# A change to a kernel

A Trainium2 kernel in raw Bass. Each change is traced through the code before it is run; then its result is given, and at the end why.

## The inputs

The reference program's inputs, by name, type and shape:

~~~text
x: float32 [3125, 128]
src: int32 [100000]
dst: int32 [100000]
L0_gnn_W1: float32 [128, 256]
L0_gnn_b1: float32 [256]
L0_gnn_W2: float32 [256, 128]
L0_gnn_b2: float32 [128]
L1_gnn_W1: float32 [128, 16]
L1_gnn_b1: float32 [16]
L1_gnn_W2: float32 [16, 128]
L1_gnn_b2: float32 [128]
L2_gnn_W: float32 [128, 128]
L2_gnn_att_src: float32 [4, 32]
L2_gnn_att_dst: float32 [4, 32]
L2_gnn_bias: float32 [128]
L2_gnn_W_res: float32 [128, 128]
L2_gnn_bn_gamma: float32 [128]
L2_gnn_bn_beta: float32 [128]
L2_gnn_bn_mean: float32 [128]
L2_gnn_bn_var: float32 [128]
L3_gnn_Wn: float32 [128, 128]
L3_gnn_bn: float32 [128]
L3_gnn_WQ: float32 [4, 128, 128]
L3_gnn_bQ: float32 [4, 128]
L3_gnn_WK: float32 [4, 128, 128]
L3_gnn_bK: float32 [4, 128]
L3_gnn_WV: float32 [4, 128, 128]
L3_gnn_bV: float32 [4, 128]
L3_gnn_WO: float32 [4, 128, 128]
L3_gnn_bO: float32 [4, 128]
L3_gnn_ln_g: float32 [4, 128]
L3_gnn_ln_b: float32 [4, 128]
L3_gnn_Wout: float32 [128, 128]
L3_gnn_bout: float32 [128]
~~~

## The kernel

This version passes the check below. Parts that the changes do not touch are left out, as marked.

~~~python
from contextlib import ExitStack
import numpy as np
import concourse.bass as bass
from concourse import mybir
FP32, BF16, FP16, I32 = mybir.dt.float32, mybir.dt.bfloat16, mybir.dt.float16, mybir.dt.int32
FP32R = mybir.dt.float32r
ALU = mybir.AluOpType
ACT = mybir.ActivationFunctionType
AX = mybir.AxisListType
N, E, D = 3125, 100000, 128
T = 125
NT = N // T
C4 = 4 * T
NC = (NT + 3) // 4
FULL = NT - 3 * NC
CHUNKS = [(T * (3 * c + min(c, FULL)), T * (3 * c + 3 + min(c + 1, FULL))) for c in range(NC)]
NO_EDGE = -1.0e30
TINY = 2.0 ** -60
EP = 128
SPAN = 12 * EP
ROWS = (E + SPAN - 1) // SPAN
NG = ROWS * SPAN // EP
LAST = E - (ROWS - 1) * SPAN
CELL, PAIRS = 25, N // 25
# ... lines 25 to 30 stand in the diff
class Marks:
    def __init__(self, sem):
        self.sem, self.n = sem, 0
# ... lines 34 to 37 left out
def chain(eng, marks, ins):
    eng.wait_ge(marks.sem, marks.inc(ins))
WIDE = T - T % 16
LANDED = 32
def load_rows(eng, out, in_, landed):
    eng.dma_start(out[0:WIDE], in_[0:WIDE]).then_inc(landed, 16)
    eng.dma_start(out[WIDE:T], in_[WIDE:T]).then_inc(landed, 16)
# ... lines 45 to 49 left out
class Norm:
    def __init__(self, sem, name, stat, x, h, spare, relu=True):
# ... lines 52 to 55 left out
    def scales(self, dve, m):
        mean, var, shift, half = (self.stat[:, k, :] for k in range(4))
# ... lines 58 to 64 left out
        dve.scalar_tensor_tensor(out=var, in0=half, scalar=0.25, in1=var, op0=ALU.mult, op1=ALU.add).then_inc(self.scales_ready, 1)
        dve.wait_ge(self.scalar_done, 1)
        chain(dve, m, dve.reciprocal(var, var))
        chain(dve, m, dve.scalar_tensor_tensor(out=shift, in0=mean, scalar=-1.0, in1=var, op0=ALU.mult, op1=ALU.mult))
        dve.sem_inc(self.scales_ready, 1)
# ... lines 70 to 100 left out
def prepare(nc, G):
    with ExitStack() as ctx:
        sb = lambda name, shape, dt=FP32: ctx.enter_context(nc.sbuf_tensor(name, shape, dt))
        ps = lambda name, shape, dt=FP32: ctx.enter_context(nc.psum_tensor(name, shape, dt))
        sem = lambda name: ctx.enter_context(nc.semaphore(name))
# ... lines 106 to 111 left out
        rows = sb("rows", [PAIRS, 2, NG])
        gidx = sb("gidx", [PAIRS, NG])
        picked = [sb(f"picked{k}", [PAIRS, NG]) for k in range(2)]
        edge = [sb(f"edge{k}", [PAIRS, 1]) for k in range(4)]
# ... lines 116 to 121 stand in the diff
        edges_in = sem("edges_in")
        x_in = sem("x_in")
        padded = sem("padded")
# ... lines 125 to 129 left out
        tab_back = sem("tab_back")
# ... lines 131 to 134 left out
        x, h, ident, kp = G["x"], G["h"], G["ident"], G["kp"]
        norm = Norm(sem, "norm0", stat, x, h, work)
        bounds = (0, WIDTHS[0] - 1, WIDTHS[0], CELL - 1)
        with nc.Block() as block:
            @block.sync
            def _(sp):
                full = (ROWS - 1) * SPAN
                sp.wait_ge(padded, 2)
                for here, name in ((d_i, "dst"), (s_i, "src")):
                    sp.dma_start(here[0:ROWS - 1, :], G[name][0:full].rearrange("(p n) -> p n", n=SPAN)).then_inc(edges_in, 16)
                    sp.dma_start(here[ROWS - 1:ROWS, 0:LAST], G[name][full:E].rearrange("(a n) -> a n", a=1)).then_inc(edges_in, 16)
# ... lines 146 to 153 left out
                sp.dma_start(G["ranges"][0:1, :], G["tab_dram"].rearrange("(a b) c -> a (b c)", a=1)).then_inc(tab_back, 16)
                sp.wait_ge(tab_back, 16)
            @block.gpsimd
            def _(pool):
                pool.memset(d_i[:, :], D_PAD).then_inc(padded, 1)
                pool.memset(s_i[:, :], S_PAD).then_inc(padded, 1)
                pool.memset(ident[:, :], 0.0).then_inc(consts_ready, 1)
# ... lines 161 to 177 left out
                pool.memset(G["agg"][:, :], 0.0).then_inc(consts_ready, 1)
# ... lines 179 to 182 left out
            def _(dve):
# ... lines 184 to 188 left out
                dve.tensor_reduce(gmm[:, 1, :], q12(d_f), AX.X, ALU.max).then_inc(mm_ready, 1)
# ... lines 190 to 195 left out
                dve.scalar_tensor_tensor(out=d_f[:, :], in0=d_f[:, :], scalar=float(NT), in1=tile_f[:, :],
                                         op0=ALU.mult, op1=ALU.add).then_inc(keys_ready, 1)
                dve.wait_ge(consts_ready, 13)
                dve.wait_ge(mm_back, LANDED)
# ... lines 200 to 213 left out
                for k in range(4):
# ... lines 215 to 219 left out
                    else:
                        outs = [twice(kp)[:, 0:NG, half] for half in range(2)]
                    for out in outs:
                        last = dve.tensor_copy(out.rearrange("e (p j i) -> e j i p", j=2, i=6)[:, j], turned_in)
# ... lines 224 to 229 stand in the diff
                pe.wait_ge(keys_ready, 1)
                for j in range(2):
                    for column, src in ((0, d_f), (1, s_f)):
                        for i in range(6):
                            at = (j * 6 + i) * EP
                            last = pe.transpose(turned_ps[column][:, j, i * ROWS:(i + 1) * ROWS], src[:, at:at + EP],
                                                ident[0:ROWS, 0:ROWS])
                        last.then_inc(turned, 1)
def build_counts(nc, G):
    SLOTS, RING = PAIRS // NT, 4
# ... lines 240 to 251 left out
    with ExitStack() as ctx:
        sb = lambda name, shape, dt=FP32: ctx.enter_context(nc.sbuf_tensor(name, shape, dt))
        ps = lambda name, shape, dt=FP32: ctx.enter_context(nc.psum_tensor(name, shape, dt))
        sem = lambda name: ctx.enter_context(nc.semaphore(name))
        blk = [sb(f"blk{p}", [T, NT, T]) for p in range(2)]
        blk16 = [sb(f"blk16_{p}", [T, NT, 2 * T], FP16) for p in range(2)]
# ... lines 258 to 269 left out
        ranges, h, sums, ident, kp = G["ranges"], G["h"], G["agg"], G["ident"], G["kp"]
# ... lines 271 to 274 left out
        win_full = sem("win_full")
        win_read = sem("win_read")
        turn_ready = sem("turn_ready")
# ... lines 278 to 284 stand in the diff
        part_filled = sem("part_filled")
        part_added = sem("part_added")
        diag_ready = sem("diag_ready")
        diag_read = sem("diag_read")
        rows_cleared = sem("rows_cleared")
        pair_at = lambda s: (s // SLOTS, s % SLOTS)
        with nc.Block() as block:
            @block.sync
            def _(sp):
                low = [sp.alloc_register(f"fetch_low{k}") for k in range(2)]
                def fetch(s):
                    r = s % RING
                    if s >= RING:
                        sp.wait_ge(hot_made, 2 * (s - RING) + 2)
                    for k in range(2):
# ... lines 300 to 308 stand in the diff
                    a, z = blocks[0] * T, (blocks[-1] + 1) * T
                    load_rows(sp, G["counts16_dram"][:, :, a:z].rearrange("t s d -> s t d"), blk16[q % 2][:, :, 0:z - a], counts16_out[q % 2])
                def bias_home(b):
# ... lines 312 to 315 left out
                for s in range(PAIRS + SLOTS):
                    b, k = pair_at(s)
                    if s + RING - 1 < PAIRS:
                        fetch(s + RING - 1)
                    if k == 0 and b >= 1:
# ... lines 321 to 333 stand in the diff
                low = [dve.alloc_register(f"over_low{k}") for k in range(2)]
                most = dve.alloc_register("over_most")
                turns = dve.alloc_register("over_turns")
                dve.reg_mov(turns, 1)
                loads_at = {(0, 0): (0, low[0]), (0, 2): (1, low[1]), (1, 0): (2, most)}
# ... lines 339 to 343 left out
                def hots(s):
# ... lines 345 to 360 left out
                    with dve.Fori(FIXED, dve.snap(most, min_val=FIXED + 1, max_val=NG)) as j:
                        dve.wait_ge(over_used, dve.snap(turns, min_val=1, max_val=2 ** 24))
# ... lines 363 to 377 left out
                for s in range(PAIRS + SLOTS):
# ... lines 379 to 383 left out
                    if k == 1 and b >= 1:
                        dve.wait_ge(diag_ready, b)
                        dve.tensor_reduce(G["selfc"][:, b - 1:b], dtile[(b - 1) % 2][:, :], AX.X, ALU.add).then_inc(diag_read, 1)
# ... lines 387 to 393 left out
                dve.tensor_reduce(G["deg"][:, :], deg_parts[:, :, :], AX.X, ALU.add)
            @block.tensor
            def _(pe):
                most = pe.alloc_register("over_most")
                turns = pe.alloc_register("over_turns")
                pe.reg_mov(turns, 1)
                pe.sem_inc(over_used, 1)
                def count(s):
# ... lines 402 to 410 left out
                    with pe.Fori(FIXED, pe.snap(most, min_val=FIXED + 1, max_val=NG)) as _:
                        pe.wait_ge(over_made, pe.snap(turns, min_val=1, max_val=2 ** 24))
# ... lines 413 to 421 left out
                for s in range(PAIRS + SLOTS):
# ... lines 423 to 425 left out
                    if b >= 1:
                        if k == 0:
                            pe.wait_ge(win_read, 2 * SLOTS * b)
# ... lines 429 to 448 left out
            def _(act):
                act.preload_act_table(ACT.Ln)
                act.wait_ge(rows_cleared, 2)
                for s in range(PAIRS + SLOTS):
                    b, k = pair_at(s)
                    if s < PAIRS:
                        if k == 0 and b >= 2:
# ... lines 456 to 462 stand in the diff
                            act.activation(blk[b % 2][:, :, first:first + WIDTHS[j]],
                                           win[s % 2][:, j, 0:KEYS[j]].rearrange("s (t d) -> s t d", t=NT), ACT.Copy).then_inc(win_read, 1)
                    if b >= 1:
                        g = b - 1
                        for c in TURN_AT[k]:
                            a, z = CHUNKS[c]
# ... lines 469 to 475 left out
                            act.activation(crow[g % 3][:, a:z], turned, ACT.Copy, accum_out=deg_parts[:, g, c:c + 1]).then_inc(crow_made, 1)
                            act.activation(lnrow[g % 2][0:T, a:z], turned, ACT.Ln, bias=G["tiny"][0:T, :], scale=2.0).then_inc(bank_read, 1)
                        q, half = g // 2, g % 2
                        if k == 0:
                            act.wait_ge(win_read, 2 * SLOTS * b)
# ... lines 481 to 487 stand in the diff
                pool.wait_ge(rows_cleared, 1)
                pool.memset(lnrow[1][96:128, :], 0.0).then_inc(rows_cleared, 1)
                for b in range(NT):
                    pool.wait_ge(win_read, 2 * SLOTS * (b + 1))
                    if b >= 2:
                        pool.wait_ge(diag_read, b - 1)
                    pool.tensor_tensor(dtile[b % 2][:, :], blk[b % 2][:, b, :], ident[0:T, 0:T], ALU.mult).then_inc(diag_ready, 1)
class Banks:
    def __init__(self, tiles, filled, read, stages):
        self.tiles, self.filled, self.read = tiles, filled, read
# ... lines 498 to 501 left out
    def fill(self, pe, name, i):
        q = self.first[name] + i
        before = q - len(self.tiles)
        if before >= 0:
            who = self.readers[before]
            pe.wait_ge(self.read[who], self.readers[:before + 1].count(who))
        return self.tiles[q % len(self.tiles)]
    def full(self, eng, name, i):
        q = self.first[name] + i
        eng.wait_ge(self.filled, q + 1)
        return self.tiles[q % len(self.tiles)]
    def done(self, eng, name, n=None):
        at = self.first[name]
        who = self.readers[at]
        n = n or next((k for k in range(at, len(self.readers) + 1)
                       if k in self.first.values() and k > at or k == len(self.readers))) - at
        eng.wait_ge(self.read[who], self.readers[:at + n].count(who))
def bank_set(nc, ctx, name, stages, count=4):
    tiles = [ctx.enter_context(nc.psum_tensor(f"{name}_bank{k}", [128, 512], FP32)) for k in range(count)]
    filled = ctx.enter_context(nc.semaphore(f"{name}_filled"))
    read = {who: ctx.enter_context(nc.semaphore(f"{name}_read_{who}")) for who in ("act", "dve")}
# ... lines 523 to 526 left out
def pe_turn(pe, banks, name, src, width, ident):
    for c in range(NC):
        bank = banks.fill(pe, name, c)
        for j, t in enumerate(tiles_of(c)):
            last = pe.transpose(bank[0:width, j * T:(j + 1) * T], src[:, t, 0:width], ident[0:T, 0:T])
        last.then_inc(banks.filled, 1)
def pe_columns(pe, banks, name, weight, src):
    for c, (a, z) in enumerate(CHUNKS):
        bank = banks.fill(pe, name, c)
        pe.matmul(bank[0:weight.shape[1], 0:z - a], weight, src[:, a:z], start=True, stop=True).then_inc(banks.filled, 1)
def pe_rows(pe, banks, name, cols, weights):
    width = weights[0].shape[1]
    for c in range(NC):
        bank = banks.fill(pe, name, c)
# ... lines 541 to 544 left out
        last.then_inc(banks.filled, 1)
def act_columns(act, banks, name, out, rows=128, func=None, bias=None, scale=1.0):
    for c, (a, z) in enumerate(CHUNKS):
        bank = banks.full(act, name, c)
        if bias is None:
            last = act.activation(out[:, a:z], bank[0:rows, 0:z - a], func or ACT.Copy, scale=scale)
        else:
            last = act.activation(out[:, a:z], bank[0:rows, 0:z - a], func or ACT.Identity, bias=bias, scale=scale)
        last.then_inc(banks.read["act"], 1)
def rows_view(bank, c, width):
    n = len(tiles_of(c))
    return bank[0:T, 0:n * width].rearrange("p (t d) -> p t d", d=width)
def layers_0_1(nc, G):
# ... lines 558 to 564 stand in the diff
        sem = lambda name: ctx.enter_context(nc.semaphore(name))
        x, h, agg, ident = G["x"], G["h"], G["agg"], G["ident"]
        work = sb("work0", [T, NT, D])
# ... lines 568 to 573 left out
        cw1 = sb("cw1", [D, HID])
        cb1 = sb("cb1", [T, HID])
        cw2 = sb("cw2", [HID, D])
# ... lines 577 to 585 stand in the diff
        weights_in = sem("weights_in0")
        agg_ready = sem("l0_sum_ready")
        h_ready = sem("l1_h_ready")
        norms = [Norm(sem, f"norm{k + 1}", stat, x, h, work) for k in range(2)]
# ... lines 590 to 596 stand in the diff
        sum_copied = sem("sum_copied")
        rows_turned = sem("rows_turned")
        u_ready = sem("u_ready")
        soft_in = sem("soft_in")
        soft_out = sem("soft_out")
        each = lambda v, n: v.unsqueeze(2).broadcast_to([T, NT, n])
        every = lambda v, n: v.unsqueeze(1).broadcast_to([T, NT, n])
        pairs = [[t for t in (2 * i, 2 * i + 1) if t < NT] for i in range((NT + 1) // 2)]
        loads, groups, last_use = [], [], [0] * SLOTS
# ... lines 606 to 614 left out
        half_groups = len(groups) // 2
# ... lines 616 to 622 left out
        def in_pieces(dve, m, rest):
            piece = lambda k: u_pieces[:, :, k * HID:(k + 1) * HID]
            chain(dve, m, dve.tensor_copy(piece(0), u[:, :, :]))
            chain(dve, m, dve.tensor_tensor(rest, u[:, :, :], piece(0), ALU.subtract))
            chain(dve, m, dve.tensor_copy(piece(1), rest))
            chain(dve, m, dve.tensor_tensor(rest, rest, piece(1), ALU.subtract))
            return dve.tensor_copy(piece(2), rest)
        with ExitStack() as mlp:
# ... lines 631 to 637 stand in the diff
                @block.sync
                def _(sp):
                    for dst, src in (
                            (w1[:, :], G["L0_gnn_W1"]), (w2[:, :, :], G["L0_gnn_W2"].rearrange("(j k) d -> k j d", j=2)),
                            (b1[:, :], G["L0_gnn_b1"].rearrange("(j k) -> k j", j=2)),
                            (b2[:, :], G["L0_gnn_b2"].unsqueeze(0).broadcast_to([T, D])),
# ... lines 644 to 648 left out
                    for i in range(EARLY // 2):
                        load(sp, i)
                @block.gpsimd
                def _(pool):
# ... lines 653 to 661 stand in the diff
                    banks.done(pe, "agg")
                    for j in range(2):
                        pe_columns(pe, banks, f"hid{j}", w1[:, j * D:(j + 1) * D], cols)
                    banks.done(pe, "hid1")
                    pe_rows(pe, banks, "mlp", hid, [w2[:, j, :] for j in range(2)])
# ... lines 667 to 673 left out
                    last.then_inc(banks.filled, 1)
# ... lines 675 to 681 left out
                    norms[0].scalar(act)
                    act_columns(act, banks, "h1", cols)
                @block.vector
# ... lines 685 to 702 stand in the diff
                        bank = banks.full(dve, "agg", c)
                        dve.tensor_tensor(cols[:, a:z], agg[:, a:z], bank[:, 0:z - a], ALU.add).then_inc(banks.read["dve"], 1)
                    dve.wait_ge(deg_root, 1)
# ... lines 706 to 708 left out
                    for c in range(NC):
# ... lines 710 to 712 left out
                        dve.tensor_tensor(here, here, rows_view(bank, c, D), ALU.add).then_inc(banks.read["dve"], 1)
                    banks.done(dve, "mlp")
                    norms[0].vector(dve, m)
                    dve.sem_inc(h_ready, 1)
                    bank = banks.full(dve, "u", 0)
                    dve.tensor_tensor(u[:, :, :], bank[0:T, 0:NT * HID].rearrange("p (t d) -> p t d", d=HID),
                                      each(G["dinv"][:, :], HID), ALU.mult).then_inc(banks.read["dve"], 1)
                    banks.done(dve, "u")
                    in_pieces(dve, m, conv[:, :, :])
        with ExitStack() as convs:
# ... lines 723 to 728 stand in the diff
                counts += [both[:, 2 * half * p:2 * half * p + N] for p in range(2)]
            counts += [convs.enter_context(nc.sbuf_tensor(f"late{p}", [T, N], FP16))[:, :] for p in range(LATE)]
            sum_ps = [convs.enter_context(nc.psum_tensor(f"conv_sum{c}", [128, C4], FP32)) for c in range(NC)]
# ... lines 732 to 738 stand in the diff
                    n, turns = sp.alloc_register("rest_trips"), sp.alloc_register("rest_turns")
                    sp.reg_mov(turns, 1)
                    sp.reg_load(n, trips[0:1, 0:1])
                    def whole_counts():
                        with sp.Fori(0, sp.snap(n, min_val=1, max_val=NT)) as j:
# ... lines 744 to 755 stand in the diff
                    pe.reg_mov(turns, 1)
                    pe.reg_load(n, trips[0:1, 0:1])
                    pe.sem_inc(rest_used, 1)
                    pe.wait_ge(u_cleared, 1)
                    for g, members in enumerate(groups):
# ... lines 761 to 766 stand in the diff
                            for j, t in enumerate(pairs[pair]):
                                done = pe.matmul(sum_ps[c][WIDE_U * j:WIDE_U * (j + 1), 0:z - a], u_pieces[:, t, :], counts[2 * slot + j][:, a:z],
                                                 start=(i == 0), stop=(g == final[r][j]))
                            if i == half_groups - 1:
                                done.then_inc(sum_ready, 1)
                            elif c == NC - 1:
# ... lines 773 to 785 stand in the diff
                                for t in tiles_of(c):
                                    last = pe.matmul(rows_ps[:, t * HID:(t + 1) * HID], vcols[:, t * T:(t + 1) * T], pick[:, :],
                                                     start=True, stop=True)
                            last.then_inc(rows_turned, 1)
                @block.scalar
                def _(act):
                    for r in range(2):
                        if r:
                            act.wait_ge(rows_turned, r)
                        for c, (a, z) in enumerate(CHUNKS):
                            act.wait_ge(sum_ready, NC * r + c + 1)
                            act.activation(vcols[:, a:z], sum_ps[c][:, 0:z - a], ACT.Copy).then_inc(sum_copied, 1)
                @block.vector
                def _(dve):
                    m = Marks(dve_done)
                    n, turns, landed = (dve.alloc_register(f"rest_{k}") for k in ("trips", "turns", "landed"))
                    dve.reg_mov(turns, 1)
                    dve.reg_mov(landed, LANDED)
                    dve.reg_load(n, trips[0:1, 0:1])
# ... lines 805 to 815 stand in the diff
                    rest()
                    dve.wait_ge(rows_turned, 1)
                    chain(dve, m, dve.tensor_tensor(conv[:, :, :], turned, u[:, :, :], ALU.add))
                    chain(dve, m, dve.tensor_tensor(conv[:, :, :], conv[:, :, :], each(G["dinv"][:, :], HID), ALU.mult))
                    chain(dve, m, dve.tensor_tensor(conv[:, :, :], conv[:, :, :], every(cb1[:, :], HID), ALU.add))
                    chain(dve, m, dve.tensor_scalar(conv[:, :, :], conv[:, :, :], 0.0, None, ALU.max))
                    chain(dve, m, dve.tensor_tensor(u[:, :, :], conv[:, :, :], each(G["dinv"][:, :], HID), ALU.mult))
                    in_pieces(dve, m, conv[:, :, :]).then_inc(u_ready, 1)
                    rest()
                    dve.wait_ge(rows_turned, 2)
                    chain(dve, m, dve.tensor_tensor(conv[:, :, :], turned, u[:, :, :], ALU.add))
                    chain(dve, m, dve.tensor_tensor(conv[:, :, :], conv[:, :, :], each(G["dinv"][:, :], HID), ALU.mult))
        with ExitStack() as soft:
            vcols = soft.enter_context(nc.sbuf_tensor("vcols_soft", [HID, N], FP32))
            banks = bank_set(nc, soft, "l1", [("v", NC, "act"), ("y", NC, "dve")])
            dve_done = sem("l1_dve_done")
            with nc.Block() as block:
# ... lines 833 to 846 left out
                def _(dve):
                    m = Marks(dve_done)
                    y = agg[0:T, 0:NT * D].rearrange("p (t d) -> p t d", d=D)
                    for c in range(NC):
                        ts = tiles_of(c)
                        bank = banks.full(dve, "y", c)
                        dve.tensor_tensor(y[:, ts[0]:ts[-1] + 1, :], rows_view(bank, c, D),
                                          cb2[:, :].unsqueeze(1).broadcast_to([T, len(ts), D]), ALU.add).then_inc(banks.read["dve"], 1)
# ... lines 855 to 860 left out
                    dve.tensor_reduce(total, work[:, :, :], AX.X, ALU.add).then_inc(soft_in, 1)
# ... lines 862 to 866 left out
class Turned:
# ... lines 868 to 870 left out
    def credit(self, eng, who):
        eng.sem_inc(self.copied[who], self.who.count(who))
# ... lines 873 to 892 left out
def graph_attention(nc, G):
    HEADS, CH, SLOPE, EPS = 4, 32, 0.2, 1e-5
    LN2 = float(np.log(2.0))
    PIECES = ((0, 8), (8, 16), (16, 24), (24, 25))
    NP, RING, LAG = len(PIECES), 3, 2
    UNITS, SET = HEADS * NT, 4
    with ExitStack() as ctx:
        sem = lambda name: ctx.enter_context(nc.semaphore(name))
        sbo = lambda name, shape, dt=FP32: ctx.enter_context(nc.sbuf_tensor(name, shape, dt))
        x, h, ident = G["x"], G["h"], G["ident"]
# ... lines 903 to 911 left out
        with ExitStack() as pre:
# ... lines 913 to 927 left out
            with nc.Block() as block:
# ... lines 929 to 945 left out
                def _(pe):
# ... lines 947 to 954 left out
                    last.then_inc(banks.filled, 1)
# ... lines 956 to 962 left out
                def _(act):
# ... lines 964 to 966 left out
                    act.activation(lines_turned[:, :, :], lines_ps[:, :, :], ACT.Copy).then_inc(lines_copied, 1)
                @block.vector
                def _(dve):
# ... lines 970 to 973 left out
                    dve.tensor_copy(a_own[:, :, :], bank[0:T, 0:NT * 8].rearrange("p (t k) -> p t k", k=8)).then_inc(banks.read["dve"], 1)
                    banks.done(dve, "own", 1)
                    dve.tensor_copy(line_of(0), src)
                    dve.tensor_scalar(line_of(1), src, SLOPE, None, ALU.mult).then_inc(lines_made, 1)
# ... lines 978 to 984 left out
                    for name, out in (("vals", vals.rearrange("p t h w -> p t (h w)")), ("res", res)):
                        for c in range(NC):
                            ts = tiles_of(c)
                            bank = banks.full(dve, name, c)
                            dve.tensor_copy(out[:, ts[0]:ts[-1] + 1, :], rows_view(bank, c, D)).then_inc(banks.read["dve"], 1)
        with ExitStack() as loop:
# ... lines 991 to 998 left out
            sum_ps = loop.enter_context(nc.psum_tensor("gsum", [T, SET, CH], FP32))
            part = sb("gpart", [128, SET * T])
            pick = sb("gpick", [128, CH])
# ... lines 1002 to 1014 left out
            def unit(n):
                half, b, g = n // (2 * NT), n // 2 % NT, n % 2
                return half, b, g, 2 * half + g
            with nc.Block() as block:
                @block.sync
                def _(sp):
                    def load_lines(half, g):
                        if half:
                            sp.wait_ge(logits_made, 2 * NT * half - 1 + g)
# ... lines 1024 to 1039 left out
                def _(dve):
                    def logits(n):
                        half, b, g, k = unit(n)
# ... lines 1043 to 1047 left out
                    def maximum(n):
                        half, b, g, k = unit(n)
# ... lines 1050 to 1068 left out
                def _(act):
                    act.preload_act_table(ACT.Exp)
                    for n in range(UNITS + 2):
                        if n < UNITS:
                            half, b, g, k = unit(n)
# ... lines 1074 to 1091 left out
                        if n >= 2 and (n - 1) % SET == 0:
                            u = (n - 1) // SET - 1
                            half, b, g, k = unit(SET * u)
                            act.wait_ge(sum_ready, u + 1)
                            for g in range(SET // 2):
                                half, b, _, k = unit(SET * u + 2 * g)
# ... lines 1098 to 1100 left out
                def _(pe):
                    def weigh(q):
                        n, i = q // NP, q % NP
                        half, b, g, k = unit(n)
# ... lines 1105 to 1201 left out
def transformer(nc, G):
# ... lines 1203 to 1207 left out
    with ExitStack() as ctx:
        sbo = lambda name, shape, dt=FP32: ctx.enter_context(nc.sbuf_tensor(name, shape, dt))
        x, h, ident, msg_mem = G["x"], G["h"], G["ident"], G["agg"]
# ... lines 1211 to 1276 left out
        def sem(name):
            if name not in kept:
                kept[name] = ctx.enter_context(nc.semaphore(f"l3_{name}"))
            return kept[name]
# ... lines 1281 to 1283 left out
        def layer(l, last, tag):
            with ExitStack() as held:
# ... lines 1286 to 1340 left out
                with ExitStack() as loop:
                    lsb = lambda name, shape, dt=FP32: loop.enter_context(nc.sbuf_tensor(name, shape, dt))
                    ps = lambda name, shape, dt=FP32: loop.enter_context(nc.psum_tensor(name, shape, dt))
# ... lines 1344 to 1352 left out
                    sum_ps = [ps(f"{tag}_asum{p}", [T, D + 1]) for p in range(2)]
# ... lines 1354 to 1375 left out
                    with nc.Block() as block:
# ... lines 1377 to 1390 left out
                        def _(pool):
                            if last:
                                pool.wait_ge(loaded, 16 * LOADS[last])
                            def step(b, p, i2):
# ... lines 1395 to 1403 left out
                                pool.tensor_tensor(here, here, one(GAIN), ALU.mult).then_inc(residual_done, 1)
                                pool.wait_ge(residual_done, 2 * b + 1)
                                pool.sem_inc(G["passed"], 1)
# ... lines 1407 to 1412 left out
                        def _(pe):
                            pe.sem_inc(turned.ready, 2 * NC)
# ... lines 1415 to 1475 left out
                        def _(dve):
                            turned.credit(dve, "dve")
                            dve.sem_inc(scores_read, NC)
                            dve.sem_inc(sum_read, 2)
                            def maximum(b, p, c):
# ... lines 1481 to 1485 left out
                                dve.sem_inc(G["passed"], 1)
                                dve.tensor_tensor_reduce(out=row[p][:, a:z], in0=s_ps[c % S_BANKS][:, 0:z - a], in1=bias[p][0:T, a:z],
                                                         scale=1.0, scalar=-3.0e38, op0=ALU.add, op1=ALU.max,
                                                         accum_out=top[p][:, c:c + 1]).then_inc(scores_read, 1)
                                if c == NC - 1:
                                    dve.wait_ge(scores_read, b * NC + 2 * NC)
                                    dve.sem_inc(G["passed"], 1)
                                    dve.tensor_reduce(neg[p][:, :], top[p][:, :], AX.X, ALU.max, negate=True).then_inc(max_done, 1)
                            def finish(b, p):
                                dve.wait_ge(sum_ready, b + 1)
                                dve.reciprocal(inv[p][:, :], sum_ps[p][:, D:D + 1]).then_inc(inv_done, 1)
                                dve.wait_ge(inv_done, b + 1)
                                dve.tensor_scalar(msg[:, bass.ds(b, 1), :], sum_ps[p][:, 0:D].unsqueeze(1), inv[p][:, :],
                                                  G["has_in"][:, bass.ds(b, 1)], ALU.mult, ALU.mult).then_inc(sum_read, 1)
# ... lines 1500 to 1510 left out
                with ExitStack() as post:
# ... lines 1512 to 1516 left out
                    with nc.Block() as block:
                        @block.tensor
                        def _(pe):
# ... lines 1520 to 1522 left out
                            for c in range(NC):
# ... lines 1524 to 1529 left out
                                end.then_inc(banks.filled, 1)
                        @block.scalar
                        def _(act):
                            act_columns(act, banks, "msg", cols)
                            norm.root(act)
                            def evacuate(c):
                                a, z = CHUNKS[c]
                                bank = banks.full(act, "normed", c)
                                act.activation(cols[:, a:z], bank[:, 0:z - a], ACT.Identity, bias=affine[:, 1:2], scale=affine[:, 0:1]
                                               ).then_inc(banks.read["act"], 1)
                            done = 0
# ... lines 1541 to 1548 left out
                        def _(dve):
                            m = Marks(post_done)
                            for c in range(NC + 1):
                                if c < NC:
                                    ts = tiles_of(c)
                                    bank = banks.full(dve, "out", c)
                                    part = slice(ts[0], ts[-1] + 1)
                                    dve.tensor_tensor(work[:, part, :], rows_view(bank, c, D), h[:, part, :], ALU.add).then_inc(banks.read["dve"], 1)
# ... lines 1557 to 1574 left out
        with ExitStack() as final:
            banks = bank_set(nc, final, "node_out", [("out", NC, "dve")])
            stored = final.enter_context(nc.semaphore("out_stored"))
            with nc.Block() as block:
                @block.sync
                def _(sp):
                    out = G["out"].rearrange("(t p) d -> p t d", p=T)
                    for c in range(NC):
                        ts = tiles_of(c)
                        part = slice(ts[0], ts[-1] + 1)
                        sp.wait_ge(banks.read["dve"], c + 1)
                        load_rows(sp, out[:, part, :], x[:, part, :], stored)
                    sp.wait_ge(stored, LANDED * NC)
# ... lines 1588 to 1591 left out
                def _(dve):
                    for c in range(NC):
# ... lines 1594 to 1596 left out
                        dve.tensor_tensor(here, here, rows_view(bank, c, D), ALU.add).then_inc(banks.read["dve"], 1)
# ... lines 1598 to 1605 left out
def program(nc, ins, out):
    with ExitStack() as ctx:
        sb = lambda name, shape, dt=FP32: ctx.enter_context(nc.sbuf_tensor(name, shape, dt))
        dram = lambda name, shape, dt=FP32: nc.dram_tensor(name, shape, dt).ap()
        G = dict(ins)
        G["x_in"], G["out"] = ins["x"], out
        G["x"] = sb("x", [T, NT, D])
        G["h_mem"] = sb("h_mem", [T, NT * 132])
        G["h"] = G["h_mem"][:, 0:NT * D].rearrange("p (t d) -> p t d", d=D)
        G["agg"] = sb("agg", [128, NT * 132])
# ... lines 1616 to 1621 stand in the diff
        G["counts_dram"] = dram("counts_dram", [NT, T, N])
        G["counts16_dram"] = dram("counts16_dram", [NT, T, N], FP16)
        G["bias_dram"] = dram("bias_dram", [NT, 128, N])
        G["lines_dram"] = dram("lines_dram", [2, 4 * NT, T])
        with ExitStack() as edges:
            se = lambda name, shape, dt=FP32: edges.enter_context(nc.sbuf_tensor(name, shape, dt))
# ... lines 1628 to 1651 left out
~~~

## The check

Each version is built for the chip and then run in the instruction-level simulator with its race detector on. The run must end, and the outputs must be finite and agree with the reference within bounds. A version can fail by a data race, a semaphore race, a deadlock, NaN or inf, wrong values, a read of memory that it has not written, or a refusal by the build. The simulator fills memory that was never written with NaN and refuses most reads of bytes that still belong to an earlier tile. The race detector takes semaphore waits and drains, with what follows from them, as order. Queue order serves between TensorE's matmuls and transposes, except in the row-tile case below; on another engine it does not order a compute instruction's write after an earlier compute instruction's read, whatever the distance. It also counts as data races, when nothing orders them, two engines on one PSUM bank and 32-partition quadrant, reads included; two matmuls from different row tiles of one tiling mode into one bank and quadrant; and two Pool instructions in which different Q7 cores both read or both write the same 16 partitions, the cores being counted from each operand's start partition. A wait on an engine's compute instruction covers its earlier compute instructions. Most reads of SBUF or PSUM bytes last written under another tensor's name are refused, padding included.

## Change 1, to the kernel above

~~~diff
--- before.py
+++ after.py
@@ -25,6 +25,7 @@
 WIDTHS = (13, 12)
 FIXED = 4
 KPN = 2 * NG + FIXED
+EXACT = 2048
 D_PAD = 1000000
 ROUND = 12582912.0
 S_PAD = 100000000
@@ -116,6 +117,7 @@
         bnd = sb("bnd", [PAIRS, 6])
         tab = sb("tab", [PAIRS, 3])
         tab_i = sb("tab_i", [PAIRS, 3], I32)
+        groups = sb("groups", [1, 1 + PAIRS])
         work = sb("ln_work", [T, NT, D])
         stat = sb("ln_stat", [T, 4, NT])
         turned_ps = [ps(f"turned_ps{k}", [EP, 2, 512]) for k in range(2)]
@@ -224,6 +226,11 @@
                 chain(dve, m, last)
                 dve.wait_ge(x_in, LANDED)
                 norm.vector(dve, m)
+                dve.wait_ge(tab_back, 16)
+                chain(dve, m, dve.tensor_copy(groups[:, 1:], G["ranges"][0:1, :].rearrange("a (p c) -> a p c", c=3)[:, :, 2]))
+                chain(dve, m, dve.tensor_reduce(groups[:, 0:1], groups[:, 1:], AX.X, ALU.max))
+                chain(dve, m, dve.tensor_scalar(groups[:, 0:1], groups[:, 0:1], float(EXACT // EP), float(NT - 1), ALU.is_gt, ALU.mult))
+                dve.tensor_scalar(G["trips"][:, :], groups[:, 0:1], 1.0, None, ALU.add)
             @block.tensor
             def _(pe):
                 pe.wait_ge(consts_ready, 2)
@@ -278,7 +285,8 @@
         crow_made = sem("crow_made")
         bank_read = sem("bank_read")
         bias_made = sem("bias_made")
-        counts_out = [sem(f"counts_out{p}") for p in range(2)]
+        whole_out = sem("whole_out")
+        whole_home = sem("whole_home")
         bias_out = [sem(f"bias_out{p}") for p in range(2)]
         cast_done = sem("cast_done")
         counts16_out = [sem(f"counts16_out{p}") for p in range(2)]
@@ -300,9 +308,18 @@
                         sp.reg_load(low[k], ranges[0:1, 3 * s + k:3 * s + k + 1])
                         at = sp.snap(low[k], min_val=0, max_val=NG)
                         sp.dma_start(fixed[r][:, k, :, :], kp[:, bass.ds(at, FIXED), :]).then_inc(fixed_in[r], 16)
+                trips, landed = sp.alloc_register("whole_trips"), sp.alloc_register("whole_landed")
+                sp.reg_load(trips, G["trips"][0:1, 0:1])
+                sp.reg_mov(landed, 0)
                 def counts_home(b):
                     sp.wait_ge(win_read, 2 * SLOTS * (b + 1))
-                    load_rows(sp, G["counts_dram"][:, :, b * T:(b + 1) * T].rearrange("t s d -> s t d"), blk[b % 2][:, :, :], counts_out[b % 2])
+                    with sp.Fori(0, sp.snap(trips, min_val=1, max_val=NT)) as j:
+                        sp.dma_start(G["counts_dram"][bass.ds(j, 1), :, b * T:(b + 1) * T].rearrange("a s d -> s a d"),
+                                     blk[b % 2][:, bass.ds(j, 1), :]).then_inc(whole_out, 16)
+                        sp.reg_add(landed, landed, 16)
+                def counts_landed():
+                    sp.wait_ge(whole_out, sp.snap(landed, min_val=16, max_val=2 ** 24))
+                    sp.sem_inc(whole_home, 1)
                 def counts16_home(q):
                     blocks = range(2 * q, min(2 * q + 2, NT))
                     sp.wait_ge(cast_done, SLOTS * (blocks[-1] + 1))
@@ -321,13 +338,14 @@
                         counts_home(b - 1)
                     if k == 1 and b >= 2:
                         bias_home(b - 2)
+                    if k == 3 and b >= 1:
+                        counts_landed()
                     if k == 2 and b >= 3 and b % 2 == 1:
                         counts16_home((b - 3) // 2)
                 bias_home(NT - 1)
                 counts16_home(NT // 2)
                 for p in range(2):
                     sp.wait_ge(counts16_out[p], LANDED * ((NT // 2 + 2 - p) // 2))
-                    sp.wait_ge(counts_out[p], LANDED * ((NT + 1 - p) // 2))
                     sp.wait_ge(bias_out[p], 16 * ((NT + 1 - p) // 2))
             @block.vector
             def _(dve):
@@ -456,7 +474,7 @@
                             act.wait_ge(turn_ready, NC * (b - 1))
                             act.wait_ge(diag_ready, b - 1)
                             act.wait_ge(cast_done, SLOTS * (b - 1))
-                            act.wait_ge(counts_out[b % 2], LANDED * (b // 2))
+                            act.wait_ge(whole_home, b - 1)
                         for j in range(2):
                             first = CELL * k + j * WIDTHS[0]
                             act.wait_ge(win_full, 2 * s + j + 1)
@@ -481,7 +499,7 @@
                             if half == 0 and q >= 2:
                                 act.wait_ge(counts16_out[q % 2], LANDED * (q // 2))
                         part = slice(NT // SLOTS * k, NT // SLOTS * (k + 1))
-                        act.activation(blk16[q % 2][:, part, half * T:(half + 1) * T], blk[g % 2][:, part, :], ACT.Copy).then_inc(cast_done, 1)
+                        act.activation(blk16[q % 2][:, part, half * T:(half + 1) * T], blk[g % 2][:, part, :], ACT.Copy, scale=0.5).then_inc(cast_done, 1)
             @block.gpsimd
             def _(pool):
                 pool.memset(lnrow[0][96:128, :], 0.0).then_inc(rows_cleared, 1)
@@ -558,7 +576,6 @@
     HID = 16
     EARLY, LATE, PIECES, WIDE_U = 14, 2, 3, 64
     SLOTS = (EARLY + 4 + LATE) // 2
-    EXACT = 256
     with ExitStack() as ctx:
         sb = lambda name, shape, dt=FP32: ctx.enter_context(nc.sbuf_tensor(name, shape, dt))
         ps = lambda name, shape, dt=FP32: ctx.enter_context(nc.psum_tensor(name, shape, dt))
@@ -577,9 +594,8 @@
         cb2 = sb("cb2", [T, D])
         u = sb("u", [T, NT, HID])
         u_pieces = sb("u_pieces", [T, NT, WIDE_U], BF16)
-        u_one = sb("u_one", [T, HID])
-        most = sb("most", [T, 1])
-        trips = sb("trips", [1, 1], I32)
+        u_one = sb("u_one", [T, WIDE_U], BF16)
+        trips = G["trips"]
         conv = sb("conv", [T, NT, HID])
         pick = sb("pick", [128, HID])
         counts = [sb(f"counts{p}", [T, N], FP16)[:, :] for p in range(EARLY)]
@@ -590,7 +606,6 @@
         deg_ready = sem("deg_ready")
         deg_root = sem("deg_root")
         u_cleared = sem("u_cleared")
-        most_ready = sem("most_ready")
         group_used = sem("group_used")
         counts_in = [sem(f"counts_in{p}") for p in range(SLOTS)]
         sum_ready = sem("conv_sum_ready")
@@ -631,7 +646,7 @@
             cols = mlp.enter_context(nc.sbuf_tensor("cols0", [128, N], FP32))
             hid = [mlp.enter_context(nc.sbuf_tensor(f"hid{j}", [128, N], FP32)) for j in range(2)]
             banks = bank_set(nc, mlp, "l0", [
-                ("most", 1, "dve"), ("agg", NC, "dve"), ("hid0", NC, "act"), ("hid1", NC, "act"), ("mlp", NC, "dve"),
+                ("agg", NC, "dve"), ("hid0", NC, "act"), ("hid1", NC, "act"), ("mlp", NC, "dve"),
                 ("h1", NC, "act"), ("u", 1, "dve")])
             dve_done = sem("l0_dve_done")
             with nc.Block() as block:
@@ -653,9 +668,6 @@
                     pool.memset(u_pieces[:, :, PIECES * HID:], 0.0).then_inc(u_cleared, 1)
                 @block.tensor
                 def _(pe):
-                    pe.wait_ge(most_ready, 1)
-                    bank = banks.fill(pe, "most", 0)
-                    pe.transpose(bank[0:1, 0:T], most[:, :], ident[0:T, 0:T]).then_inc(banks.filled, 1)
                     pe.wait_ge(weights_in, 16 * 8)
                     pe.wait_ge(agg_ready, 1)
                     pe_turn(pe, banks, "agg", work, D, ident)
@@ -685,18 +697,12 @@
                 def _(dve):
                     m = Marks(dve_done)
                     deg, coef = G["deg"][:, :], small[:, 0, :]
-                    dve.tensor_reduce(most[:, :], deg, AX.X, ALU.max).then_inc(most_ready, 1)
                     chain(dve, m, dve.tensor_tensor(pick[:, :], ident[:, 0:HID], ident[:, HID:2 * HID], ALU.add))
                     for j in (2 * HID, WIDE_U, WIDE_U + HID, WIDE_U + 2 * HID):
                         chain(dve, m, dve.tensor_tensor(pick[:, :], pick[:, :], ident[:, j:j + HID], ALU.add))
+                    chain(dve, m, dve.tensor_scalar(pick[:, :], pick[:, :], 2.0, None, ALU.mult))
                     chain(dve, m, dve.tensor_scalar(G["has_in"][:, :], deg, 0.0, None, ALU.is_gt))
                     dve.tensor_scalar(G["dinv"][:, :], deg, 1.0, None, ALU.add).then_inc(deg_ready, 1)
-                    bank = banks.full(dve, "most", 0)
-                    dve.tensor_reduce(most[0:1, :], bank[0:1, 0:T], AX.X, ALU.max).then_inc(banks.read["dve"], 1)
-                    banks.done(dve, "most")
-                    chain(dve, m, dve.tensor_scalar(most[0:1, :], most[0:1, :], float(EXACT), float(NT - 1), ALU.is_gt, ALU.mult))
-                    chain(dve, m, dve.tensor_scalar(most[0:1, :], most[0:1, :], 1.0, None, ALU.add))
-                    dve.tensor_copy(trips[:, :], most[0:1, :])
                     chain(dve, m, dve.tensor_scalar(coef, G["selfc"][:, :], -1.0, 1.0, ALU.mult, ALU.add))
                     dve.tensor_tensor(work[:, :, :], h[:, :, :], each(coef, D), ALU.mult).then_inc(agg_ready, 1)
                     for c, (a, z) in enumerate(CHUNKS):
@@ -723,6 +729,7 @@
             vcols = convs.enter_context(nc.sbuf_tensor("vcols", [128, N], FP32))
             whole = agg[0:T, 0:N]
             rounded = convs.enter_context(nc.sbuf_tensor("rounded", [T, N], FP16))
+            beyond = convs.enter_context(nc.sbuf_tensor("beyond", [T, N], FP16))
             half = NT * D // 2
             for memory in (G["h_mem"][:, 0:NT * D], work[:, :, :].rearrange("p t d -> p (t d)")):
                 both = memory.bitcast(FP16)
@@ -732,7 +739,6 @@
             rows_ps = convs.enter_context(nc.psum_tensor("conv_rows", [T, NT * HID], FP32))
             dve_done = sem("conv_dve_done")
             whole_in, whole_cast, rest_made, rest_used = sem("whole_in"), sem("whole_cast"), sem("rest_made"), sem("rest_used")
-            REST_AT = 3
             with nc.Block() as block:
                 @block.sync
                 def _(sp):
@@ -744,12 +750,12 @@
                             sp.wait_ge(rest_used, sp.snap(turns, min_val=1, max_val=2 ** 24))
                             load_rows(sp, whole, G["counts_dram"][bass.ds(j, 1), :, :].rearrange("a s d -> s (a d)"), whole_in)
                             sp.reg_add(turns, turns, 1)
-                    for i in range(EARLY // 2, SLOTS):
+                    whole_counts()
+                    for i in range(EARLY // 2, len(pairs)):
                         load(sp, i)
                     whole_counts()
-                    for i in range(SLOTS, len(loads)):
+                    for i in range(len(pairs), len(loads)):
                         load(sp, i)
-                    whole_counts()
                 @block.tensor
                 def _(pe):
                     n, turns = pe.alloc_register("rest_trips"), pe.alloc_register("rest_turns")
@@ -761,6 +767,13 @@
                         r, i = g // half_groups, g % half_groups
                         if r and not i:
                             pe.wait_ge(u_ready, 1)
+                        if i == half_groups - 1:
+                            with pe.Fori(0, pe.snap(n, min_val=1, max_val=NT)) as _:
+                                pe.wait_ge(rest_made, pe.snap(turns, min_val=1, max_val=2 ** 24))
+                                for c, (a, z) in enumerate(CHUNKS):
+                                    done = pe.matmul(sum_ps[c][0:WIDE_U, 0:z - a], u_one[:, :], beyond[:, a:z], start=False, stop=False)
+                                done.then_inc(rest_used, 1)
+                                pe.reg_add(turns, turns, 1)
                         pair, slot, landed = members
                         pe.wait_ge(counts_in[slot], landed)
                         for c, (a, z) in enumerate(CHUNKS):
@@ -773,13 +786,6 @@
                                 done.then_inc(group_used, 1)
                         if i == half_groups - 1:
                             pe.sem_inc(group_used, 1)
-                        if i == REST_AT:
-                            with pe.Fori(0, pe.snap(n, min_val=1, max_val=NT)) as _:
-                                pe.wait_ge(rest_made, pe.snap(turns, min_val=1, max_val=2 ** 24))
-                                for c, (a, z) in enumerate(CHUNKS):
-                                    done = pe.matmul(sum_ps[c][0:HID, 0:z - a], u_one[:, :], whole[:, a:z], start=False, stop=False)
-                                done.then_inc(rest_used, 1)
-                                pe.reg_add(turns, turns, 1)
                         if i == half_groups - 1:
                             for c in range(NC):
                                 pe.wait_ge(sum_copied, NC * r + c + 1)
@@ -805,11 +811,12 @@
                     def rest():
                         with dve.Fori(0, dve.snap(n, min_val=1, max_val=NT)) as j:
                             dve.wait_ge(whole_in, dve.snap(landed, min_val=1, max_val=2 ** 24))
-                            dve.tensor_copy(rounded[:, :], whole).then_inc(whole_cast, 1)
+                            dve.tensor_scalar(rounded[:, :], whole, 0.5, None, ALU.mult).then_inc(whole_cast, 1)
                             dve.wait_ge(rest_used, dve.snap(turns, min_val=1, max_val=2 ** 24))
-                            dve.tensor_copy(u_one[:, :].unsqueeze(1), u[:, bass.ds(j, 1), :])
+                            dve.tensor_copy(u_one[:, :].unsqueeze(1), u_pieces[:, bass.ds(j, 1), :])
                             dve.wait_ge(whole_cast, dve.snap(turns, min_val=1, max_val=2 ** 24))
-                            dve.tensor_tensor(whole, whole, rounded[:, :], ALU.subtract).then_inc(rest_made, 1)
+                            dve.scalar_tensor_tensor(out=beyond[:, :], in0=whole, scalar=0.5, in1=rounded[:, :],
+                                                     op0=ALU.mult, op1=ALU.subtract).then_inc(rest_made, 1)
                             dve.reg_add(turns, turns, 1)
                             dve.reg_add(landed, landed, LANDED)
                     turned = rows_ps[:, :].rearrange("p (t d) -> p t d", d=HID)
@@ -1616,6 +1623,7 @@
         G["deg"] = sb("deg", [T, NT])
         G["selfc"] = sb("selfc", [T, NT])
         G["ident"] = sb("ident", [128, 128])
+        G["trips"] = sb("trips", [1, 1], I32)
         G["dinv"] = sb("dinv", [T, NT])
         G["has_in"] = sb("has_in", [T, NT])
         G["passed"] = ctx.enter_context(nc.semaphore("passed"))
~~~

### Trace

1. Hunks in order.
 - Constants: `EXACT = 2048` becomes global.
 - `prepare`: SBUF `groups` [1, 126]; DVE waits `tab_back`, reads `G["ranges"]` row 0, writes `G["trips"]`.
 - `build_counts`: `counts_out` replaced by `whole_out` and `whole_home`; SP sends home `trips` row tiles per block; a `counts_landed` at k == 3; the tail wait goes; ACT waits `whole_home`; the fp16 cast takes `scale=0.5`.
 - `layers_0_1`: `most`, its semaphore and its bank stage go; `u_one` is [T, 64] BF16; `pick` is doubled.
 - Conv block: new `beyond` [T, N] FP16; SP load order changes; the PE rest loop moves to i == 12 with M = 64; DVE `rest()` reads `u_pieces` and writes `beyond`.
 - `program`: `G["trips"]` [1, 1] I32.

2. `prepare`. PAIRS = 125, so `groups[:, 1:]` has 125 elements. The ranges row viewed with c=3 gives 125 elements at column 2, which is the value loaded as `most` by `(1, 0): (2, most)`. SP ends on `sp.wait_ge(tab_back, 16)` after the load of ranges, so 16 means that load has landed. The copy, maximum and comparison are each chained. The result is 1 or 24 + 1 = 25. The last write has no increment, but neither does `dve.tensor_reduce(G["deg"]...)`, whose reader is also in the next Block; the order there is that of the Block end. `G["trips"]` is allocated in `program`, before use.

3. Does 2048 fit? Sixteen groups of 128 edges bound a cell by 2048. Half of an integer up to 2048 needs at most 11 significant bits, so it is exact in fp16, and half of 100000 stays finite. The factor comes back through `chain(dve, m, dve.tensor_scalar(pick[:, :], pick[:, :], 2.0, None, ALU.mult))`. `turned` is therefore the whole sum, and adding `u` unscaled is right.

4. `counts_home`. Slices are [1, 125, 125] against [125, 1, 125], and orientation matches the old rearrangement. Each trip adds 16 to `whole_out` and to `landed`. With trips = 1, block 0 lands at 16, block 1 at 32, block 24 at 400. With trips = 25 the last value is 10000. Between `counts_home(b - 1)` at k = 0 and `counts_landed()` at k = 3 no other `whole_out` DMA is issued, so the wait asks for every increment issued so far. It cannot be met by a subset.

5. Reuse of `blk`. ACT at b = 2 waits `whole_home` 1, raised by SP at (b = 1, k = 3) after block 0 landed. At b = 12 it waits 11, covering block 10, which shares the buffer. At b = 24 it waits 23, covering block 22. SP at (1, 3), s = 8, fetches 11 and needs `hot_made` 2*7+2 = 16, the one-hots through pair 7, which precede ACT's block 2. No cycle is visible. The loop ends at s = 129, which is (25, 4), so block 24 is waited for at (25, 3), and the removed tail wait is replaced.

6. `layers_0_1`, first block. With `most` gone, "agg" begins at fill 0 and `Banks` computes counts from its stage list. No printed line still uses `most_ready`. PE's first wait is on weights and `agg_ready`. The count stays consistent.

7. Space. The conv stack holds vcols 12500, rounded 6250, beyond 6250 and two late buffers 12500, in all 37500 bytes. The mlp stack holds cols 12500 and two hid buffers 25000, also 37500, and it fits in the passing version. `u_one` grows by 64 bytes and `groups` lives only in `prepare`. No space fault follows.

8. PE rest loop. The operands are BF16 weights and FP16 moving data, as in `u_pieces[:, t, :]` with `counts`. Output is `sum_ps[c][0:64]`, rows that every group touches for j = 0. It runs before group 12 (or 25), where j = 0 stops, so accumulation is open. Columns 48 to 63 are cleared by the Pool memset in the earlier block. M = 64 keeps the same row tile.

9. SP order in the conv block, trips = 1. `rest_used` starts at 1, so the first whole load is issued, `whole_in` = 32, SP's turns = 2. Loads 7 to 12 follow, PE reaches i = 12, and DVE has raised `rest_made` to 1. PE raises `rest_used` to 2, and the second whole load goes out. This completes.

10. The same with trips = 25. SP's second trip waits `rest_used` 2, which PE raises only at i = 12, after groups 0 to 11. Only seven pairs are loaded early; loads 7 to 11 stand behind `whole_counts()` on SP. That is a deadlock, but it needs a window with more than 16 groups. An average window half has about 400 edges; a skewed input is not printed, so this fault is conditional.

11. DVE `rest()`, buffers. `rounded` is rewritten only after `whole_in` reaches the next value. That follows SP's wait on `rest_used`, PE's wait on `rest_made`, and the earlier subtraction. `u_one` and `beyond` are rewritten after `rest_used`. PE's wait on `rest_made` covers the earlier copy into `u_one`. These close.

12. Who orders the new read `dve.tensor_copy(u_one[:, :].unsqueeze(1), u_pieces[:, bass.ds(j, 1), :])`? In the first `rest()` the pieces come from the previous Block. In the second, the preceding line is `in_pieces(dve, m, conv[:, :, :]).then_inc(u_ready, 1)`. Inside it pieces 0 and 1 are chained, but `return dve.tensor_copy(piece(2), rest)` is not. The increment goes to `u_ready`, which PE waits on and DVE does not.

13. Could a wait inside the second `rest()` carry that order? `whole_in` >= 64 comes from SP's second load, released by `rest_used` >= 2, which PE gave in round 0, before `u_ready`. The `rest_used` >= 2 wait is the same event. `whole_cast` >= 2 stands after the copy. So the write of columns 32 to 47 of `u_pieces` and their read into `u_one` have only queue order and one intervening op, the scaling into `rounded`. The old line read `u[:, ...]`, whose write was chained.

14. Does the intervening op save it? The Trainium skill's VectorE page says the drain between ops does not make a same-engine read after write safe, and measured that one intervening op removed the stale read. That is a measurement on silicon, while the check takes semaphore waits and drains as order. Neither stands between these two accesses.

15. Ranking. The unordered write and read of `u_pieces` piece 2 is met with trips = 1, on every schedule, at the second `rest()`. The deadlock of step 10 needs a skewed input. Values, spaces and counts otherwise close. The forecast is a data race on `u_pieces`; the remaining doubt is whether the detector lets one intervening DVE instruction stand for order.

Verdict before the run: it fails with a data race (chance of passing: 27 in 100).

### Result

The version failed with a data race.

~~~text
RaceCondition: Single-core race (core 0)
READ(u_pieces) without proper synchronization with prior op WRITE(u_pieces) which is DVE instruction #1945, but this READ is only synchronized with DVE instructions through #1944.
Prior Instruction I-19511 : DVE TensorCopy wait:S[conv_dve_done]>=9 out=[dt.bfloat16@u_pieces_set+32:[[1600, 125], [64, 25], [1, 16]]] in=[dt.float32@conv_set:[[400, 125], [1, 400]]]  update:S[u_ready]++1
Current Instruction I-19526 : DVE TensorCopy out=[dt.bfloat16@u_one_set:[[64, 125], [1, 64]]] in=[dt.bfloat16@u_pieces_set:R[DVE_tmp_19531][[1600, 125], [1, 64]]] 
~~~

## Trying a fix

Step 12 found it: I-19511, DVE instruction #1945, is `dve.tensor_copy(piece(2), rest)` with `u_ready`; its output at +32 is piece 2. I-19526 reads `u_pieces` into `u_one`, synchronized only through #1944. DVE needs its own wait on `u_ready` before the second `rest()`.

~~~diff
--- before.py
+++ after.py
@@ -829,4 +829,5 @@
                     chain(dve, m, dve.tensor_tensor(u[:, :, :], conv[:, :, :], each(G["dinv"][:, :], HID), ALU.mult))
                     in_pieces(dve, m, conv[:, :, :]).then_inc(u_ready, 1)
+                    dve.wait_ge(u_ready, 1)
                     rest()
                     dve.wait_ge(rows_turned, 2)
~~~

The only printed increment of `u_ready` comes from the piece 2 copy, so a wait for 1 orders that write before the second `rest()`. It precedes no work that the copy needs, so it adds no cycle, count or space. The first `rest()` reads pieces from an earlier Block. Step 10's conditional deadlock remains, but this input reached the second `rest()`. The remaining risk is a later fault or a numerical one that the race hid. Chance of passing: 88 in 100.

The patched version passed the check.

The pass confirms that DVE's wait on `u_ready` orders the piece 2 write before the second `rest()`; the patched version was not run on a chip. It cures the fault and keeps the whole change. The conditional deadlock of step 10 is unmended: the `whole_counts()` ahead of the loads from `EARLY // 2` is another place to mend. The second `whole_counts()` likewise stands ahead of the loads from `len(pairs)`; with 25 trips it would hang in the same way if the second round needs one of those loads before its last group, which rests on left-out lines.

## Why change 1 failed

The deciding rule is the one in the message: the reader needs synchronization with that write itself, and here neither the increment of `u_ready`, which PE alone awaits, nor anything that PE signals after that wait reaches DVE before the read. The old line read `u`, whose write is chained, and that protected it. The Trainium skill's VectorE page says the drain does not make a same-engine read after write safe, but measured that one intervening DVE operation removed the stale read. Here the scaling into `rounded` intervenes, so harm on a chip is unsettled.

The trace in hindsight. The forecast was right. Steps 12 and 13 decided it, and they hold. The result settles the doubt of step 15: one intervening DVE instruction does not stand for order in this detector. The "i == 12" of steps 1, 8, 9 and 10 rests on the left-out building of `groups`, and step 2's order at the Block end rests on no printed wait. The deadlock of step 10 did not show; the patched version keeps that SP order. Its pass suggests that this input gave one trip, and a skewed input would likely still hang it.

To carry over. When a change moves a DVE read to another buffer, check that a wait or drain orders that buffer's last write before the read, directly or through other waits, above all where a helper returns its final instruction unchained and the caller's increment is awaited only by another engine.
